# A change to a kernel

A Trainium2 kernel in raw Bass. Each change is traced through the code before it is run; then its result is given, and at the end why.

## The inputs

From the reference program:

~~~python
kernel_name = 'mk_adaln_d1_jaxref_r8_02bd31'
~~~

The reference program's inputs, by name, type and shape:

~~~text
L0_attn_x: float32 [8, 512, 128]
L0_attn_Wq: float32 [128, 128]
L0_attn_Wk: float32 [128, 128]
L0_attn_Wv: float32 [128, 256]
L0_attn_Wg: float32 [128, 256]
L0_attn_gk_w1: float32 [128, 16]
L0_attn_gk_w2: float32 [16, 128]
L0_attn_gk_b: float32 [128]
L0_attn_Wo: float32 [256, 128]
L0_attn_rms_w: float32 [64]
L0_ffn_router_w: float32 [8, 128]
L0_ffn_w1: float32 [8, 512, 128]
L0_ffn_w2: float32 [8, 128, 512]
L0_c: float32 [8, 128]
L0_wmod: float32 [128, 768]
~~~

## The kernel

This version passes the check below. Parts that the changes do not touch are left out, as marked.

~~~python
from contextlib import ExitStack
import numpy as np
import concourse.bass as bass
from concourse import mybir
F32 = mybir.dt.float32
F32R = mybir.dt.float32r
I32, U32 = mybir.dt.int32, mybir.dt.uint32
ALU = mybir.AluOpType
ACT = mybir.ActivationFunctionType
AX = mybir.AxisListType
P = 128
B, T, D = 8, 512, 128
H, HK, HV = 4, 32, 64
DK, DV = H * HK, H * HV
LR = 16
C = T // P
SUB = 32
NS = P // SUB
E, HID = 8, 512
KH = HID // P
HB = 2
KB = KH // HB
EPS = 1e-5
GATE_NORM = 16.0
MODS = 6
N = B * T
TOP = 2
BT = 256
BH = BT // P
REG = N + BT
SPARE = E * REG
ROWS = SPARE + BT
RING = 4
NBLK = (TOP * N + E * (BT - 1)) // BT
TURN = 8
EARLY = B - 2
EB = 16
LATE = NBLK - EB
assert EB % TURN == 0 and EB * BT <= TOP * T * EARLY - E * (BT - 1) + BT - 1
TURNS = (LATE - 2) // TURN
HELD = 5
CLASSES = 3
VE = CLASSES * E
SNAPS = sorted({EARLY - 1, B - 3, B - 2, B - 1})
CLOSED = [(TOP * T * (B - 2 + k) + E * (BT - 1)) // BT for k in range(CLASSES - 1)]
WARM = (12, 0)
RW = D + 2
KW = NS * (P + SUB)
LW = P + E
def build_program(nc, x, cT, wmod, wq, wk, wvg, gk_w1, gk_w2, gk_b, wo, rms_w, rwT, w1T, w2T, out):
    rows_dram = nc.dram_tensor("expert_rows", (ROWS, RW), F32, kind="Internal").ap()
    y_dram = nc.dram_tensor("expert_out", (TOP * N, D), F32, kind="Internal").ap()
    gate_dram = nc.dram_tensor("gate_rows", (1, B * 2 * D), F32, kind="Internal").ap()
    with ExitStack() as ctx:
        def sb(name, shape, dt=F32):
            return ctx.enter_context(nc.sbuf_tensor(name, shape, dt))
        def bank(name):
            return ctx.enter_context(nc.psum_tensor(name, [P, 512], F32))
        def sem(name):
            return ctx.enter_context(nc.semaphore(name))
# ... lines 61 to 64 left out
        X = sb("X", [P, B, C, D])
# ... lines 66 to 71 left out
        XR = [sb(f"XR{r}", [P, BH, RW]) for r in range(RING)]
# ... lines 73 to 76 left out
        G = [sb(f"G{u}", [P, KH, BT]) for u in range(2)]
        YS = [sb(f"YS{r}", [P, BH, D]) for r in range(TURN)]
        a_ctx = ExitStack()
        def sa(name, shape, dt=F32):
            return a_ctx.enter_context(nc.sbuf_tensor(name, shape, dt))
        CT = sa("CT", [P, B])
# ... lines 83 to 88 left out
        RmsW = sa("RmsW", [P, 1])
        Causal = sa("Causal", [P, P])
        Earlier = sa("Earlier", [P, P])
        Ones = sa("Ones", [P, P])
        HeadMask = sa("HeadMask", [P, H, HV])
        IotaE = sa("IotaE", [P, E])
        EpsC = sa("EpsC", [P, 1])
        Place = sa("Place", [P, B, TOP, C], I32)
        RegE = sa("RegE", [P, E])
        Jn = sa("Jn", [P, NBLK])
        SC = sa("SC", [P, 4, B])
        SilC = sa("SilC", [P, B])
        Cols = sa("Cols", [P, 4, B])
        WoB = sa("WoB", [P, 2, D])
        St6 = sa("St6", [P, 2, C, 6])
        Pad = sa("Pad", [P, 1])
        MV = sa("MV", [P, 2, C, 2])
        LnV, Rstd = sa("LnV", [P, 2, C]), sa("Rstd", [P, 2, C])
        Nmr = sa("Nmr", [P, C])
        Xh = sa("Xh", [P, C, D])
        HT = sa("HT", [P, T])
        H2T = sa("H2T", [P, T])
        Rl, Ln1 = sa("Rl", [P, T]), sa("Ln1", [P, T])
        Cum = sa("Cum", [P, C, NS, SUB])
        Dif = sa("Dif", [P, T])
        EK, EQ = sa("EK", [P, T]), sa("EQ", [P, T])
        Fx, Fe = sa("Fx", [P, C, NS, NS]), sa("Fe", [P, C, NS, NS])
        Fst = sa("Fst", [P, C, NS])
        Decay = sa("Decay", [P, C])
        KT = sa("KT", [P, C, KW])
        KE = sa("KE", [P, C - 1, NS, SUB])
        QE = sa("QE", [P, T])
        QB = sa("QB", [P, H, T])
        QS = sa("QS", [P, C - 1, NS, SUB])
        VG = sa("VG", [P, C, DV])
        Sg = [sa(f"Sg{u}", [P, C, DV]) for u in range(2)]
        KEt = sa("KEt", [P, 3, P])
        PT = [sa(f"PT{i}", [P, H, P]) for i in range(2)]
        S = [sa(f"S{c}", [P, DV]) for c in range(3)]
        Stmp = sa("Stmp", [P, 2, DV])
        Sgn = Stmp[0:B].rearrange("p a v -> p (a v)").rearrange("p (j d) -> p j d", j=4)
        O = sa("O", [P, C, DV])
        Ms = sa("Ms", [P, 2, C * H])
        OT = sa("OT", [P, 2, T])
# ... lines 133 to 136 left out
        H2 = sa("H2", [P, C, D])
        HR = [sa(f"HR{u}", [P, TOP, C, RW]) for u in range(2)]
# ... lines 139 to 161 left out
        Y = sb("Y", [P, B, TOP, C, D])
# ... lines 163 to 174 left out
        CNT = C * E
        def is_early(j):
            return isinstance(j, int) and j < EB
        def slot_of(j, r):
            return j if is_early(j) else r
        def slot_free(eng, j, r, turn):
            if not is_early(j):
                wait(eng, f"ysc{r}", (turn - EB // TURN + 1) * (16 * BH))
        def bank_x(j, r):
            return ((psK, psS1) if is_early(j) else (psK, psT))[r % 2]
        def bank_h(j, r):
            return (pjA, pjB) if is_early(j) or r % 2 else (psS0, psS1)
        def bank_y(j, r):
            return psD if is_early(j) or r % 2 else psO
        names = ("c_in wmod_in gl_in proj_in attn_in w1_in w2_in xin0 xin1 xin2 ident_a ident const hmask count0 "
                 "silu_act silu_dve cols_ps cols rows_all_ps rows_all rows_ab rows_mul rows_fin gate_row gate "
                 "wgl_ps wgl neg_b wo_fin bn1 mv1 lnv1 rstd1 nmr xhat1 xT1 hT gl_ps relu gl_sb ex1 ln1 cum dif fd "
                 "expk expq fx q_ps k_ps vg_ps vg sg khat koff ke qe qblk qs ket_ps ket ds_ps dt_ps s_st s_tmp "
                 "sc_ps pt o_ps sq o_sb ms lnms rms onrm oT_ps oT wo_b at_ps x2 bn2 mv2 lnv2 rstd2 xhat2 xT2 h2T "
                 "lg_ps row_h row_id top at sel2 sel carry count pos_ps slot place2 slotu sh ex sum w01 scat0 scat1 held "
                 "w_lo steps table0 cnt_ps cnt_sb table tab_row tab_e pad_at padrow pads "
                 "xt_ps xt_hi xt_lo w1_b h_ps gelu y_ps ys ids xblk0 xblk1 xblk2 xblk3 "
                 "ysc0 ysc1 ysc2 ysc3 ysc4 ysc5 ysc6 ysc7 ysc8 ysum ygb yfin out_dma ").split()
        names += [f"y_in{b}" for b in range(B)]
        s = {n: sem(n) for n in names}
        def wait(eng, name, value):
            if isinstance(value, int) and value <= 0:
                return
            eng.wait_ge(s[name], value)
        block = ctx.enter_context(nc.Block())
        def last(b):
            return b == B - 1
        def part(piece, which):
            return lambda b, u: piece(b, u, which)
        def pipeline(eng, order, turns, drain, extra, **piece):
            steps = [(word.split(":")[0], int(word.split(":")[1])) for word in order.split()]
            assert sorted(n for n, k in steps) == sorted(piece)
            rest = []
            for t in range(-max(k for n, k in steps), B - min(k for n, k in steps)):
                for name, k in steps:
                    if 0 <= t + k < B:
                        if t < turns:
                            piece[name](t + k, (t + k) % 2)
                        else:
                            rest.append((name, t + k))
            done = [word.split(":") for word in drain.split() if ":" in word]
            assert sorted(rest) == sorted((name, int(b)) for name, b in done)
            for word in drain.split():
                if ":" in word:
                    name, b = word.split(":")
                    piece[name](int(b), int(b) % 2)
                else:
                    extra(word)
        def block_pipeline(a, b, c):
            def step(j, r, turn, rest):
                if rest >= 2:
                    a(j + 2, (r + 2) % TURN, turn + (r + 2) // TURN)
                if rest >= 1:
                    b(j + 1, (r + 1) % TURN, turn + (r + 1) // TURN)
                c(j, r, turn)
            def early(word):
                if word == "fill":
                    a(0, 0, 0)
                    a(1, 1, 0)
                    b(0, 0, 0)
                    return
                first, _, end = word.partition("-")
                for j in range(int(first), int(end or first) + 1):
                    step(j, j % TURN, j // TURN, 2)
            return step, early
        def run_blocks(eng, step, then=lambda j: None):
            with eng.Fori(0, TURNS) as i:
                for r in range(TURN):
                    step(i * TURN + (EB + r), r, i + EB // TURN, 2)
            for j in range(EB + TURNS * TURN, NBLK):
                step(j, j % TURN, j // TURN, NBLK - 1 - j)
                then(j)
        def nothing(j, r, turn):
            pass
# ... lines 254 to 278 left out
            def first_row(j):
                return sp.value_load(Tab[0:1, 0, j:j + 1] if isinstance(j, int) else Tab[0:1, 0, bass.ds(j, 1)], min_val=0, max_val=SPARE)
            def load(at, r):
                sp.dma_start(XR[r][:], rows_dram[bass.ds(at, BT), :].rearrange("(j p) d -> p j d", p=P)).then_inc(s[f"xblk{r}"], 16)
            def next_load(j, r):
                wait(sp, "xt_ps", j + (1 - RING))
                wait(sp, "ids", j + (1 - RING))
                load(first_row(j), r)
# ... lines 287 to 303 left out
            def results(blocks):
                for r in range(TURN):
                    sp.wait_ge(s[f"ysc{r}"], 16 * BH * (1 + sum(j % TURN == r for j in range(EB, blocks))))
                sp.wait_ge(s[f"ysc{TURN}"], 16 * BH * (EB - TURN))
            yv = y_dram.rearrange("(b p n) d -> p b (n d)", p=P, b=B)
            def fetch(b):
                sp.dma_start(Y[:, b, :, :, :].rearrange("p k c d -> p (k c d)"), yv[:, b, :]).then_inc(s[f"y_in{b}"], 16)
            ov = out.rearrange("b (c p) d -> p b c d", p=P)
            def store(b):
                sp.wait_ge(s["yfin"], b + 1)
                sp.dma_start(ov[:, b, :, :], X[:, b, :, :]).then_inc(s["out_dma"], 16)
# ... lines 315 to 365 left out
            def carry_wait():
                nc.gpsimd.tensor_tensor(PadP[:], IdRw[:, 0:1], IdRw[:, 0:1], ALU.mult).then_inc(s["held"], 1)
# ... lines 368 to 379 left out
            def c(j, r, turn):
                wait(pool, "held", j + B - 1 if isinstance(j, int) and j < HELD else j + B)
                wait(pool, "ys", j * BH + BH)
                carry_wait()
                to = slot_of(j, r)
                for half in range(BH):
                    nc.gpsimd.indirect_dma_start(
                        y_dram, bass.IndirectOffsetOnAxis(ap=Ids[to][:, half, 0:1], axis=0), YS[to][:, half, :], None,
                        bounds_check=TOP * N - 1, oob_is_err=False).then_inc(s[f"ysc{min(to, TURN)}"], 16)
# ... lines 389 to 392 left out
        def _(act):
            loaded = []
            def table(name):
                if loaded != [name]:
                    loaded[:] = [name]
                    nc.scalar.preload_act_table_set(name)
            LOG, SILU, GELU = "natural_log_exp_and_others", "silu_and_others", "gelu_and_others"
# ... lines 400 to 402 left out
            act.wait_ge(s["silu_act"], 1)
            nc.scalar.activation(SC[:, 1, :], SC[:, 0, :], ACT.Exp, scale=-1.0).then_inc(s["silu_act"], 1)
            act.wait_ge(s["silu_act"], 2)
            nc.scalar.activation(SC[:, 2, :], SC[:, 1, :], ACT.Ln, bias=1.0).then_inc(s["silu_act"], 1)
            act.wait_ge(s["silu_dve"], 1)
            nc.scalar.activation(SC[:, 3, :], SC[:, 3, :], ACT.Exp).then_inc(s["silu_act"], 1)
            def setup():
                act.wait_ge(s["cols_ps"], 1)
                for j in range(4):
                    nc.scalar.activation(Cols[:, j, :], bSetup[:, j * B:(j + 1) * B], ACT.Identity, bias=float(j % 2)).then_inc(s["cols"], 1)
                act.wait_ge(s["rows_all_ps"], 1)
                nc.scalar.copy(Wmod[0:B, 0:2 * D], bRows[0:B, 0:2 * D]).then_inc(s["rows_all"], 1)
                act.wait_ge(s["wgl_ps"], 1)
                nc.scalar.copy(Wgl[:], bWgl[:, 0:DK]).then_inc(s["wgl"], 1)
            def root(b, k, mv, lnv, out):
                table(LOG)
                if b == 0:
                    act.wait_ge(s["const"], 1)
                wait(act, mv, C * b + C)
                nc.scalar.activation(LnV[:, k, :], MV[:, k, :, 1], ACT.Ln, bias=EpsC[:]).then_inc(s[lnv], 1)
                wait(act, lnv, b + 1)
                nc.scalar.activation(Rstd[:, k, :], LnV[:, k, :], ACT.Exp, scale=-0.5).then_inc(s[out], 1)
            def r1(b, u):
                root(b, 0, "mv1", "lnv1", "rstd1")
            def r2(b, u):
                root(b, 1, "mv2", "lnv2", "rstd2")
            def n1(b, u):
                wait(act, "nmr", b + 1)
                wait(act, "xT1", b)
                for c in range(C):
                    ins = nc.scalar.activation(Xh[:, c, :], X[:, b, c, :], ACT.Identity, scale=Rstd[:, 0, c:c + 1], bias=Nmr[:, c:c + 1])
                ins.then_inc(s["xhat1"], 1)
                if b == 0:
                    setup()
            def ht(b, u):
                if b == 0:
                    act.wait_ge(s["cols"], 4)
                wait(act, "xT1", b + 1)
                wait(act, "gl_ps", b)
                wait(act, "q_ps", b)
                wait(act, "k_ps", b)
                wait(act, "vg_ps", C * b)
                nc.scalar.activation(HT[:], bXT[:], ACT.Identity, scale=Cols[:, 1, b:b + 1],
                                     bias=Cols[:, 0, b:b + 1]).then_inc(s["hT"], 1)
            def rl(b, u):
                wait(act, "gl_ps", b + 1)
                wait(act, "cum", C * b)
                wait(act, "neg_b", 1)
                nc.scalar.activation(Rl[:], bGl[:], ACT.Relu, bias=NegGb[:], scale=-1.0).then_inc(s["relu"], 1)
            def ab(b, u):
                wait(act, "gl_ps", b + 1)
                wait(act, "cum", C * b)
                nc.scalar.activation(Ln1[:], bGl[:], ACT.Abs, bias=Gb[:]).then_inc(s["gl_sb"], 1)
            def ex(b, u):
                table(LOG)
                wait(act, "gl_sb", b + 1)
                nc.scalar.activation(Ln1[:], Ln1[:], ACT.Exp, scale=-1.0).then_inc(s["ex1"], 1)
            def ln(b, u):
                table(LOG)
                wait(act, "ex1", b + 1)
                nc.scalar.activation(Ln1[:], Ln1[:], ACT.Ln, bias=1.0).then_inc(s["ln1"], 1)
            def ek(b, u):
                table(LOG)
                wait(act, "dif", b + 1)
                wait(act, "khat", b)
                nc.scalar.activation(EK[:], Dif[:], ACT.Exp, scale=1.0 / GATE_NORM).then_inc(s["expk"], 1)
            def eq(b, u):
                table(LOG)
                wait(act, "dif", b + 1)
                wait(act, "qe", b)
                nc.scalar.activation(EQ[:], Dif[:], ACT.Exp, scale=-1.0 / GATE_NORM).then_inc(s["expq"], 1)
            def fx(b, u):
                table(LOG)
                wait(act, "fd", 2 * b + 2)
                wait(act, "koff", 3 * b)
                wait(act, "ke", b)
                wait(act, "qs", b)
                wait(act, "s_st", 3 * b)
                nc.scalar.activation(Fe[:], Fx[:], ACT.Exp, scale=1.0 / GATE_NORM).then_inc(s["fx"], 1)
                nc.scalar.activation(Fst[:], Cum[:, :, :, SUB // 2 - 1], ACT.Exp, scale=-1.0 / GATE_NORM).then_inc(s["fx"], 1)
                nc.scalar.activation(Decay[:], Cum[:, :, NS - 1, SUB - 1], ACT.Exp, scale=-1.0 / GATE_NORM).then_inc(s["fx"], 1)
            def qb(b, u):
                wait(act, "qe", b + 1)
                wait(act, "sc_ps", C * b)
                for h in range(H):
                    nc.scalar.activation(QB[:, h, :], QE[:], ACT.Copy, scale=HeadMask[:, h, 0:1]).then_inc(s["qblk"], 1)
            def vg(b, u, c):
                wait(act, "vg_ps", C * b + c + 1)
                wait(act, "o_ps", C * (b - 1) + c + 1)
                wait(act, "ds_ps" if c < 2 else "dt_ps", b if c < 3 else 0)
                nc.scalar.copy(VG[:, c, :], bV[c][:, 0:DV]).then_inc(s["vg"], 1)
            def sg(b, u, c):
                table(SILU)
                wait(act, "vg_ps", C * b + c + 1)
                wait(act, "o_sb", 2 * (b - 2) + c // 2 + 1)
                nc.scalar.activation(Sg[u][:, c, :], bV[c][:, DV:], ACT.Silu).then_inc(s["sg"], 1)
            def kev(b, u):
                wait(act, "ket_ps", b + 1)
                wait(act, "ds_ps", b)
                wait(act, "dt_ps", b)
                nc.scalar.copy(KEt[:], bKet[:, 0:3 * P].rearrange("p (c k) -> p c k", c=3)).then_inc(s["ket"], 1)
            def sq(b, u, half):
                wait(act, "o_ps", C * b + 2 * half + 2)
                wait(act, "ms", b)
                if b == 0:
                    act.wait_ge(s["gate_row"], 16)
                nc.scalar.activation(Sq[:, 2 * half:2 * half + 2, :], bO[half][:].rearrange("p (c v) -> p c v", c=2),
                                     ACT.Square).then_inc(s["sq"], 1)
            def rm(b, u):
                table(LOG)
                wait(act, "ms", b + 1)
                nc.scalar.activation(Ms[:, 1, :], Ms[:, 0, :], ACT.Ln, scale=1.0 / HV, bias=EpsC[:]).then_inc(s["lnms"], 1)
                wait(act, "lnms", b + 1)
                nc.scalar.activation(Ms[:, 1, :], Ms[:, 1, :], ACT.Exp, scale=-0.5).then_inc(s["rms"], 1)
            def ot(b, u, j):
                wait(act, "oT_ps", 2 * b + j + 1)
                wait(act, "at_ps", b)
                nc.scalar.copy(OT[:, j, :], bOT[j][:]).then_inc(s["oT"], 1)
            def h2t(b, u):
                wait(act, "xT2", b + 1)
                wait(act, "lg_ps", 2 * b)
                nc.scalar.activation(H2T[:], bH2T[:], ACT.Identity, scale=Cols[:, 3, b:b + 1],
                                     bias=Cols[:, 2, b:b + 1]).then_inc(s["h2T"], 1)
            def be(b, u, j):
                wait(act, "lg_ps", 2 * b + j + 1)
                if j == 0:
                    wait(act, f"scat{u}", (b - u) * (16 * TOP * C // 2))
                h2 = bLg[j][:, 0:2 * LW].rearrange("p (o c w) -> p o c w", o=1, c=2)[:, :, :, 0:D].to_broadcast([P, TOP, 2, D])
                nc.scalar.copy(HR[u][:, :, 2 * j:2 * j + 2, 0:D], h2).then_inc(s["row_h"], 1)
                if j == 1:
                    nc.scalar.copy(HR[u][:, :, :, D:D + 1].rearrange("p k c o -> p k (c o)").bitcast(I32), Place[:, b, :, :]).then_inc(s["row_id"], 1)
            def sex(b, u):
                table(LOG)
                wait(act, "sh", b + 1)
                wait(act, "w01", b)
                nc.scalar.activation(Ex[:], Sh[:], ACT.Exp).then_inc(s["ex"], 1)
            def b(j, r, turn):
                for n in range(HB):
                    k = slice(n * KB, (n + 1) * KB)
                    table(GELU)
                    wait(act, "h_ps", j * HB + (n + 1))
                    if n == 0:
                        wait(act, "y_ps", j - 1)
                    nc.scalar.activation(G[r % 2][:, k, :], bank_h(j, r)[n][:].rearrange("p (k t) -> p k t", k=KB),
                                         ACT.Gelu).then_inc(s["gelu"], 1)
            def a(j, r, turn):
                wait(act, "xt_ps", j + 1)
                wait(act, "h_ps", j * HB - HB)
                nc.scalar.copy(XThi[r % 2][:], bank_x(j, r)[:, 0:BT]).then_inc(s["xt_hi"], 1)
            def c(j, r, turn):
                wait(act, "y_ps", j + 1)
                slot_free(act, j, r, turn)
                wait(act, "ids", j + 1)
                to = slot_of(j, r)
                y = bank_y(j, r)[:, 0:BT].rearrange("p (h d) -> p h d", h=BH)
                for half in range(BH):
                    nc.scalar.activation(YS[to][:, half, :], y[:, half, :], ACT.Copy,
                                         scale=Ids[to][:, half, 1:2].bitcast(F32)).then_inc(s["ys"], 1)
            step, early_blocks = block_pipeline(a, b, c)
            def weights(j):
                act.wait_ge(s["tab_e"], 1)
                at = act.value_load(Tab[0:1, 1, j:j + 1], min_val=0, max_val=E - 1)
                nc.scalar.copy(W1b[j][:], W1[:, bass.ds(at, 1), :, :].rearrange("p o a n -> p (o a) n")).then_inc(s["w1_b"], 1)
            def early(word):
                if word in ("weights0", "weights1"):
                    weights(int(word[-1]))
                elif word == "fill_a":
                    a(0, 0, 0)
                    a(1, 1, 0)
                elif word == "fill_b":
                    b(0, 0, 0)
                else:
                    early_blocks(word)
            pipeline(act, (
                "ek:0 rm:-1 vg1:0 eq:0 sg0:0 ot0:-1 ot1:-1 kev:0 qb:0 sg1:0 vg2:0 sg2:0 sg3:0 ht:1 r2:-1 r1:2 "
                "ab:1 rl:1 ex:1 ln:1 h2t:-1 vg3:0 be0:-1 be1:-1 sq0:0 n1:2 sq1:0 vg0:1 fx:1 sex:-1"),
                     B - 1, (
                "ek:7 rm:6 vg1:7 eq:7 sg0:7 ot0:6 ot1:6 kev:7 qb:7 sg1:7 vg2:7 sg2:7 sg3:7 r2:6 weights0 h2t:6 "
                "vg3:7 weights1 be0:6 be1:6 sq0:7 sq1:7 fill_a sex:6 rm:7 fill_b 0 1 ot0:7 ot1:7 2 r2:7 3 4 "
                "h2t:7 5 be0:7 be1:7 sex:7 6-15"), early,
                     r1=r1, n1=n1, ht=ht, rl=rl, ab=ab, ex=ex, ln=ln, ek=ek, eq=eq, fx=fx, qb=qb, kev=kev,
                     vg0=part(vg, 0), vg1=part(vg, 1), vg2=part(vg, 2), vg3=part(vg, 3),
                     sg0=part(sg, 0), sg1=part(sg, 1), sg2=part(sg, 2), sg3=part(sg, 3),
                     sq0=part(sq, 0), sq1=part(sq, 1), rm=rm, ot0=part(ot, 0), ot1=part(ot, 1),
                     r2=r2, h2t=h2t, be0=part(be, 0), be1=part(be, 1), sex=sex)
            run_blocks(act, step)
        @block.vector
        def _(dve):
            v = nc.vector
            dve.wait_ge(s["silu_act"], 3)
            v.scalar_tensor_tensor(SC[:, 3, :], CT[:], 0.0, SC[:, 2, :], ALU.min, ALU.subtract).then_inc(s["silu_dve"], 1)
            dve.wait_ge(s["silu_act"], 4)
            v.tensor_tensor(SilC[:], CT[:], SC[:, 3, :], ALU.mult).then_inc(s["silu_dve"], 1)
            dve.wait_ge(s["silu_dve"], 2)
            def setup():
                v.memset(HeadMask[:], 0.0).then_inc(s["hmask"], 1)
                dve.wait_ge(s["hmask"], 1)
                for h in range(H):
                    v.memset(HeadMask[h * HK:(h + 1) * HK, h, :], 1.0).then_inc(s["hmask"], 1)
                dve.wait_ge(s["gl_in"], 48)
                v.tensor_scalar(NegGb[:], Gb[:], -1.0, None, ALU.mult).then_inc(s["neg_b"], 1)
                dve.wait_ge(s["rows_all"], 1)
                gates, sg, ab = RowsAll, Sgn[:, 0:2, :], Sgn[:, 2:4, :]
                v.tensor_scalar(sg, gates, 0.0, 2.0, ALU.is_ge, ALU.mult).then_inc(s["rows_ab"], 1)
                v.tensor_scalar(ab, gates, -1.0, None, ALU.mult).then_inc(s["rows_ab"], 1)
                dve.wait_ge(s["rows_ab"], 2)
                v.scalar_tensor_tensor(ab, gates, 0.25, ab, ALU.max, ALU.max).then_inc(s["rows_mul"], 1)
                dve.wait_ge(s["rows_mul"], 1)
                v.scalar_tensor_tensor(gates, sg, -1.0, ab, ALU.add, ALU.mult).then_inc(s["rows_fin"], 1)
                dve.wait_ge(s["const"], 11)
                v.tensor_copy(Count[0:1, :, C:], RegE[0:1, :].rearrange("p (e o) -> p e o", o=1)).then_inc(s["count0"], 1)
                dve.wait_ge(s["hmask"], 1 + H)
                dve.wait_ge(s["count0"], 1)
            def low(n):
                dve.wait_ge(s["w1_in"], 16)
                e = slice(2 * n, 2 * n + 2)
                v.tensor_copy(W1[:, e, 0, :], W1[:, e, 1, :].bitcast(F32)).then_inc(s["w_lo"], 1)
                dve.wait_ge(s["w_lo"], 2 * n + 1)
                v.tensor_tensor(W1[:, e, 1, :], W1[:, e, 1, :].bitcast(F32), W1[:, e, 0, :].bitcast(F32), ALU.subtract).then_inc(s["w_lo"], 1)
            def stats(b, k, bn, mv):
                for c in range(C):
                    v.bn_stats(St6[:, k, c, :], X[:, b, c, :]).then_inc(s[bn], 1)
                wait(dve, bn, C * b + C)
                v.memset(Pad[:], 0.0)
                for c in range(C):
                    v.bn_aggr(MV[:, k, c, :], St6[:, k, c, :]).then_inc(s[mv], 1)
            def st1(b, u):
                dve.wait_ge(s[f"xin{b}" if b < 2 else "xin2"], 16)
                stats(b, 0, "bn1", "mv1")
            def nb(b, u):
                wait(dve, "rstd1", b + 1)
                wait(dve, "xhat1", b)
                v.scalar_tensor_tensor(Nmr[:], MV[:, 0, :, 0], -1.0, Rstd[:, 0, :], ALU.mult, ALU.mult).then_inc(s["nmr"], 1)
                if b == 0:
                    setup()
            def st2(b, u):
                wait(dve, "x2", b + 1)
                v.memset(Pad[:], 0.0)
                stats(b, 1, "bn2", "mv2")
            def n2(b, u):
                wait(dve, "rstd2", b + 1)
                wait(dve, "xT2", b)
                for c in range(C):
                    v.tensor_scalar(H2[:, c, :], X[:, b, c, :], MV[:, 1, c, 0:1], Rstd[:, 1, c:c + 1],
                                    ALU.subtract, ALU.mult).then_inc(s["xhat2"], 1)
            def scan(b, u):
                wait(dve, "ln1", b + 1)
                wait(dve, "relu", b + 1)
                wait(dve, "fx", 3 * b)
                for c in range(C):
                    t = slice(c * P, (c + 1) * P)
                    v.tensor_tensor_scan(Cum[:, c, :, :].rearrange("p i s -> p (i s)"), Ln1[:, t], Rl[:, t], 0.0,
                                         ALU.add, ALU.add).then_inc(s["cum"], 1)
                if 0 < b <= 4:
                    low(b - 1)
            ref = Cum[:, :, :, SUB // 2 - 1:SUB // 2]
            def dif(b, u):
                wait(dve, "cum", C * b + C)
                wait(dve, "expk", b)
                wait(dve, "expq", b)
                v.tensor_tensor(Dif[:].rearrange("p (n s) -> p n s", s=SUB), Cum[:].rearrange("p c i s -> p (c i) s"),
                                ref.rearrange("p c i o -> p (c i) o").to_broadcast([P, C * NS, SUB]), ALU.subtract).then_inc(s["dif"], 1)
            def fd(b, u):
                wait(dve, "cum", C * b + C)
                wait(dve, "fx", 3 * b)
                src = ref.rearrange("p c i o -> p c (i o)")
                v.tensor_tensor(Fx[:, :, 0:3, :], src.rearrange("p c (o i) -> p c o i", o=1).to_broadcast([P, C, 3, NS]),
                                ref[:, :, 1:NS, :].to_broadcast([P, C, 3, NS]), ALU.subtract).then_inc(s["fd"], 1)
                v.tensor_tensor(Fx[:, :, 3, :], src, Cum[:, :, NS - 1, SUB - 1:SUB].to_broadcast([P, C, NS]), ALU.subtract).then_inc(s["fd"], 1)
            kdiag = KT[:].rearrange("p c (i w) -> p c i w", w=P + SUB)[:, :, :, 0:SUB]
            def khat(b, u):
                wait(dve, "k_ps", b + 1)
                wait(dve, "expk", b + 1)
                wait(dve, "sc_ps", C * b)
                v.tensor_tensor(kdiag, bK[:].rearrange("p (c i s) -> p c i s", c=C, i=NS),
                                EK[:].rearrange("p (c i s) -> p c i s", c=C, i=NS), ALU.mult).then_inc(s["khat"], 1)
            def kt(b, u):
                wait(dve, "khat", b + 1)
                wait(dve, "fx", 3 * b + 1)
                for i in range(1, NS):
                    v.tensor_tensor(KT[:, :, i * P:i * P + i * SUB].rearrange("p c (j s) -> p c j s", s=SUB), kdiag[:, :, 0:i, :],
                                    Fe[:, :, i - 1, 0:i].rearrange("p c (j o) -> p c j o", o=1).to_broadcast([P, C, i, SUB]),
                                    ALU.mult).then_inc(s["koff"], 1)
            def ke(b, u):
                wait(dve, "khat", b + 1)
                wait(dve, "fx", 3 * b + 1)
                wait(dve, "ket_ps", b)
                v.tensor_tensor(KE[:], kdiag[:, 0:C - 1], Fe[:, 0:C - 1, NS - 1, :].rearrange("p c (j o) -> p c j o", o=1).to_broadcast([P, C - 1, NS, SUB]),
                                ALU.mult).then_inc(s["ke"], 1)
            def qe(b, u):
                wait(dve, "wo_fin", 1)
                wait(dve, "q_ps", b + 1)
                wait(dve, "expq", b + 1)
                wait(dve, "qblk", H * b)
                v.scalar_tensor_tensor(QE[:], bQ[:], float(HK ** -0.5), EQ[:], ALU.mult, ALU.mult).then_inc(s["qe"], 1)
            def qs(b, u):
                wait(dve, "qe", b + 1)
                wait(dve, "fx", 3 * b + 2)
                wait(dve, "o_ps", C * b)
                v.tensor_tensor(QS[:], QE[:, P:].rearrange("p (c i s) -> p c i s", c=C - 1, i=NS),
                                Fst[:, 1:, :].rearrange("p c (i o) -> p c i o", o=1).to_broadcast([P, C - 1, NS, SUB]),
                                ALU.mult).then_inc(s["qs"], 1)
            hm = HeadMask[:].rearrange("p h v -> p (h v)")
            cm = Causal[:].rearrange("p (o t) -> p o t", o=1).to_broadcast([P, H, P])
            def mk(b, u, c):
                wait(dve, "sc_ps", C * b + c + 1)
                wait(dve, "o_ps", C * b + c - 1)
                v.tensor_tensor(PT[c % 2][:], bSc[c][:].rearrange("p (h t) -> p h t", h=H), cm,
                                ALU.mult).then_inc(s["pt"], 1)
            def sta(b, u):
                wait(dve, "ds_ps", b + 1)
                wait(dve, "dt_ps", b + 1)
                wait(dve, "o_ps", C * b - 2)
                v.tensor_tensor(S[0][:], bDs[:, 0:DV], hm, ALU.mult).then_inc(s["s_st"], 1)
                for c in (1, 2):
                    v.tensor_tensor(Stmp[:, c - 1, :], bDs[:, DV:2 * DV] if c == 1 else bDt[:, 0:DV], hm,
                                    ALU.mult).then_inc(s["s_tmp"], 1)
            def stb(b, u):
                wait(dve, "fx", 3 * b + 3)
                wait(dve, "o_ps", C * b)
                for c in (1, 2):
                    wait(dve, "s_tmp", 2 * b + c)
                    wait(dve, "s_st", 3 * b + c)
                    v.scalar_tensor_tensor(S[c][:], S[c - 1][:], Decay[:, c:c + 1], Stmp[:, c - 1, :],
                                           ALU.mult, ALU.add).then_inc(s["s_st"], 1)
            def gt(b, u, half):
                wait(dve, "sq", 2 * b + half + 1)
                wait(dve, "sg", C * b + 2 * half + 2)
                wait(dve, "oT_ps", 2 * b)
                c = slice(2 * half, 2 * half + 2)
                v.tensor_tensor(O[:, c, :], bO[half][:].rearrange("p (c v) -> p c v", c=2), Sg[u][:, c, :], ALU.mult).then_inc(s["o_sb"], 1)
            def ms(b, u):
                wait(dve, "sq", 2 * b + 2)
                v.tensor_reduce(Ms[:, 0, :], Sq[:].rearrange("p c (h v) -> p (c h) v", h=H), axis=AX.X, op=ALU.add).then_inc(s["ms"], 1)
            def on(b, u):
                wait(dve, "o_sb", 2 * b + 2)
                wait(dve, "rms", b + 1)
                v.tensor_tensor(O[:].rearrange("p c (h v) -> p (c h) v", h=H), O[:].rearrange("p c (h v) -> p (c h) v", h=H),
                                Ms[:, 1, :].rearrange("p (n o) -> p n o", o=1).to_broadcast([P, C * H, HV]), ALU.mult).then_inc(s["onrm"], 1)
            def wob(b, u):
                wait(dve, "wo_fin", 1)
                wait(dve, "gate", 16)
                wait(dve, "at_ps", b)
                v.tensor_tensor(WoB[:], Wo[:], Gate[:, b, 0, :].rearrange("p (o d) -> p o d", o=1).to_broadcast([P, 2, D]),
                                ALU.mult).then_inc(s["wo_b"], 1)
            def x2(b, u):
                wait(dve, "at_ps", b + 1)
                v.tensor_tensor(X[:, b, :, :], bPr[:].rearrange("p (c d) -> p c d", c=C), X[:, b, :, :], ALU.add).then_inc(s["x2"], 1)
# ... lines 751 to 770 left out
            def rs(b, u):
                wait(dve, "top", C * b + C)
                wait(dve, "ex", b)
                v.tensor_tensor(Sh[:], Top[:], Top[:, :, 0:1].to_broadcast([P, C, E]), ALU.subtract).then_inc(s["sh"], 1)
# ... lines 775 to 804 left out
            def link(ins):
                chain[0] += 1
                ins.then_inc(s["table"], 1)
                dve.wait_ge(s["table"], chain[0])
            def early_table():
                dve.wait_ge(s["xT1"], B)
# ... lines 811 to 841 left out
            def took_blocks():
                took, before = NbE[:, 3, :], NbE[:, 4, :]
                steps()
                link(v.tensor_scalar(took, NbE[:, 2, :], float(EB), None, ALU.min))
                link(v.tensor_tensor(before, NbE[:, 2, :], NbE[:, 1, :], ALU.subtract))
                link(v.tensor_scalar(before, before, float(EB), None, ALU.min))
                link(v.tensor_tensor(took, took, before, ALU.subtract))
            def late_counts():
                dve.wait_ge(s["sc_ps"], C * B)
                above, many, ends = Ve[:, 0, :], Ve[:, 1, :], Ve[:, 2, :]
                link(v.tensor_scalar(CnI[:, 0, :], Cn[:].rearrange("p k e -> p (k e)"), float(BT - 1), None, ALU.add))
# ... lines 853 to 860 left out
            def over_late(a):
                return a.rearrange("p (o v) -> p o v", o=1).to_broadcast([P, LATE, VE])
            def late_experts():
                jn = Jn[:, 0:LATE].rearrange("p (j o) -> p j o", o=1).to_broadcast([P, LATE, VE])
                link(v.tensor_tensor(Le[:, 0, :, :], over_late(Ve[:, 2, :]), jn, ALU.is_le))
                link(v.tensor_tensor(Le[:, 1, :, :], Le[:, 0, :, :], over_late(Step[:, 1, :]), ALU.mult))
                link(v.tensor_reduce(Bl[:, 0, :], Le[:, 1, :, :], axis=AX.X, op=ALU.add))
                v.tensor_copy(Tab[:, 1, EB:], Bl[:, 0, :]).then_inc(s["tab_e"], 1)
            def late_rows():
                link(v.tensor_tensor(Le[:, 0, :, :], Le[:, 0, :, :], over_late(Ve[:, 3, :]), ALU.mult))
                link(v.tensor_reduce(Bl[:, 1, :], Le[:, 0, :, :], axis=AX.X, op=ALU.add))
                link(v.tensor_scalar(Bl[:, 2, :], Jn[:, 0:LATE], float(BT), Ve[:, 0, 0:1], ALU.mult, ALU.add))
                link(v.tensor_tensor(Bl[:, 3, :], Bl[:, 1, :], Bl[:, 2, :], ALU.add))
                v.tensor_scalar(Tab[:, 0, EB:], Bl[:, 3, :], float(SPARE), None, ALU.min).then_inc(s["tab_row"], 1)
                dve.wait_ge(s["tab_e"], 2)
            def a(j, r, turn):
# ... lines 877 to 884 left out
                wait(dve, "xt_hi", j + 1)
                v.tensor_tensor(XTlo[r % 2][:], bank_x(j, r)[:, 0:BT], XThi[r % 2][:].bitcast(F32), ALU.subtract).then_inc(s["xt_lo"], 1)
            step, early_blocks = block_pipeline(a, nothing, nothing)
            def early(word):
                if word == "table":
                    early_table()
                elif word == "table1":
                    early_rows()
                elif word == "took":
                    took_blocks()
                elif word == "table2":
                    late_counts()
                elif word == "table3":
                    late_experts()
                elif word == "table4":
                    late_rows()
                else:
                    early_blocks(word)
            pipeline(dve, (
                "qe:0 qs:0 st1:2 kt:0 x2:-1 st2:-1 mk0:0 sta:0 mk1:0 n2:-1 stb:0 wob:0 mk2:0 nb:2 scan:1 fd:1 "
                "mk3:0 gt0:0 ra:-1 dif:1 rs:-1 gt1:0 ms:0 rd:-1 rc:-1 khat:1 on:0 ke:1"),
                     B - 1, (
                "qe:7 qs:7 kt:7 table x2:6 st2:6 mk0:7 sta:7 mk1:7 n2:6 stb:7 wob:7 mk2:7 table1 mk3:7 gt0:7 "
                "ra:6 rs:6 gt1:7 ms:7 fill rd:6 0 on:7 rc:6 1 took 2 x2:7 st2:7 3 n2:7 4 5 ra:7 rs:7 6 rc:7 rd:7 "
                "7 table2 8 table3 9 table4 10-15"), early,
                     st1=st1, nb=nb, scan=scan, dif=dif, fd=fd, khat=khat, kt=kt, ke=ke, qe=qe, qs=qs,
                     mk0=part(mk, 0), mk1=part(mk, 1), mk2=part(mk, 2), mk3=part(mk, 3), sta=sta, stb=stb,
                     gt0=part(gt, 0), gt1=part(gt, 1), ms=ms, on=on, wob=wob, x2=x2, st2=st2, n2=n2,
                     ra=ra, rs=rs, rc=rc, rd=rd)
            def combine(b):
                dve.wait_ge(s[f"y_in{b}"], 16)
                v.tensor_tensor(Y[:, b, 0, :, :], Y[:, b, 0, :, :], Y[:, b, 1, :, :], ALU.add).then_inc(s["ysum"], 1)
                dve.wait_ge(s["ysum"], b + 1)
                gb = Gate[:, b, 1, :].rearrange("p (o d) -> p o d", o=1).to_broadcast([P, C, D])
                v.tensor_tensor(Y[:, b, 0, :, :], Y[:, b, 0, :, :], gb, ALU.mult).then_inc(s["ygb"], 1)
                dve.wait_ge(s["ygb"], b + 1)
                v.tensor_tensor(X[:, b, :, :], Y[:, b, 0, :, :], X[:, b, :, :], ALU.add).then_inc(s["yfin"], 1)
            def then(j):
                if 0 <= j - (NBLK - 5) < 5:
                    combine(j - (NBLK - 5))
            run_blocks(dve, step, then)
            for b in range(5, B):
                combine(b)
        @block.tensor
        def _(pe):
            mm = nc.tensor.matmul
            def warm(n):
                for i in range(n):
                    mm(bWarm[:, 0:P], Id, Id, start=True, stop=True)
# ... lines 934 to 946 left out
            def T1(b, u):
                wait(pe, "ket", b)
                wait(pe, "xhat1", b + 1)
                for c in range(C):
                    ins = nc.tensor.transpose(bXT[:, c * P:(c + 1) * P], Xh[:, c, :], Id)
                ins.then_inc(s["xT1"], 1)
            def gl(b, u):
                wait(pe, "pt", C * b - 3)
                if b == 0:
                    pe.wait_ge(s["cols"], 4)
                    pe.wait_ge(s["rows_all"], 1)
                    pe.wait_ge(s["wgl"], 1)
                wait(pe, "hT", b + 1)
                mm(bGl[:], Wgl[:], HT[:], start=True, stop=True).then_inc(s["gl_ps"], 1)
            def q(b, u):
                wait(pe, "relu", b + 1)
                wait(pe, "gl_sb", b + 1)
                pe.wait_ge(s["proj_in"], 48)
                wait(pe, "hT", b + 1)
                mm(bQ[:], Wq[:], HT[:], start=True, stop=True).then_inc(s["q_ps"], 1)
            def k(b, u):
                if b > 0:
                    wait(pe, "pt", C * (b - 1) + 3)
                wait(pe, "row_h", 2 * b - 3)
                wait(pe, "at", C * (b - 2) + 2)
                pe.wait_ge(s["proj_in"], 48)
                wait(pe, "hT", b + 1)
                mm(bK[:], Wk[:], HT[:], start=True, stop=True).then_inc(s["k_ps"], 1)
            def vp(b, u, c):
# ... lines 976 to 978 left out
                elif c == 1:
                    wait(pe, "sq", 2 * b - 1)
                    wait(pe, "o_sb", 2 * b - 1)
                elif c == 2:
                    wait(pe, "pt", C * b - 2)
                else:
                    wait(pe, "vg", C * b + 1)
# ... lines 986 to 989 left out
            def ket(b, u):
                wait(pe, "hT", b + 1)
                wait(pe, "sq", 2 * b)
                wait(pe, "o_sb", 2 * b)
                wait(pe, "ke", b + 1)
                for c in range(C - 1):
                    ins = nc.tensor.transpose(bKet[:, c * P:(c + 1) * P], KE[:, c, :, :].rearrange("p i s -> p (i s)"), Id)
                ins.then_inc(s["ket_ps"], 1)
            def score(b, u, c):
                if c == 0:
                    wait(pe, "qe", b + 1)
                elif c == 1:
                    wait(pe, "vg", C * b + 3)
                    wait(pe, "sg", C * b + 3)
                elif c == 2:
                    wait(pe, "khat", b + 1)
                    wait(pe, "x2", b)
                else:
                    wait(pe, "s_tmp", 2 * b + 2)
# ... lines 1009 to 1011 left out
                for i in range(NS):
                    t0 = c * P + i * SUB
                    ins = mm(ps[:, :, i, :], KT[:, c, i * P:(i + 1) * P], QB[:, :, t0:t0 + SUB], start=True, stop=True)
                ins.then_inc(s["sc_ps"], 1)
            def ds(b, u):
                wait(pe, "oT", 2 * b - 1)
                wait(pe, "ket", b + 1)
                wait(pe, "vg", C * b + 2)
                for c in range(2):
                    ins = mm(bDs[:, c * DV:(c + 1) * DV], KEt[:, c, :], VG[:, c, :], start=True, stop=True)
                ins.then_inc(s["ds_ps"], 1)
            def dt(b, u):
                wait(pe, "pt", C * b)
                wait(pe, "ket", b + 1)
                wait(pe, "vg", C * b + 3)
                mm(bDt[:, 0:DV], KEt[:, 2, :], VG[:, 2, :], start=True, stop=True).then_inc(s["dt_ps"], 1)
            def carried(b, u, c):
                if c == 2:
                    wait(pe, "hT", min(b + 2, B))
                    wait(pe, "ket", b + 1)
                wait(pe, "qs", b + 1)
                wait(pe, "s_st", 3 * b + c)
                mm(bO[c // 2][:, c % 2 * DV:(c % 2 + 1) * DV], QS[:, c - 1, :, :].rearrange("p i s -> p (i s)"), S[c - 1][:],
                   start=(c < 3), stop=False, skip_group_check=True)
            def within(b, u, c):
                if c == 0:
                    wait(pe, "vg", C * b + 2)
                    wait(pe, "sg", C * b + 2)
                wait(pe, "pt", C * b + c + 1)
                wait(pe, "vg", C * b + c + 1)
                for h in range(H):
                    o = bO[c // 2][:, c % 2 * DV + h * HV:c % 2 * DV + (h + 1) * HV]
                    ins = mm(o, PT[c % 2][:, h, :], VG[:, c, h * HV:(h + 1) * HV],
                             start=(c == 0), stop=(c == 0 or h == H - 1), skip_group_check=True)
                ins.then_inc(s["o_ps"], 1)
            def to(b, u, j):
                if j == 0:
# ... lines 1049 to 1051 left out
                else:
                    wait(pe, "khat", min(b + 2, B))
                    wait(pe, "row_h", 2 * b - 1)
                    wait(pe, "at", C * b - 2)
                wait(pe, "onrm", b + 1)
                for c in range(C):
                    ins = nc.tensor.transpose(bOT[j][:, c * P:(c + 1) * P], O[:, c, j * P:(j + 1) * P], Id)
                ins.then_inc(s["oT_ps"], 1)
            def pr(b, u):
                wait(pe, "oT", 2 * b + 2)
                wait(pe, "wo_b", b + 1)
                wait(pe, "oT", 2 * b + 2)
                for c in range(C):
                    for j in range(2):
                        ins = mm(bPr[:, c * P:(c + 1) * P], OT[:, j, c * P:(c + 1) * P], WoB[:, j, :],
                                 start=(j == 0), stop=(j == 1))
                ins.then_inc(s["at_ps"], 1)
            def th2(b, u):
                wait(pe, "oT", 2 * b + 1)
                wait(pe, "s_tmp", 2 * min(b + 2, B) - 1)
                wait(pe, "xhat2", C * b + C)
                for c in range(C):
                    ins = nc.tensor.transpose(bH2T[:, c * P:(c + 1) * P], H2[:, c, :], Id)
                ins.then_inc(s["xT2"], 1)
            def lb(b, u, j):
                if j == 0:
                    wait(pe, "pt", min(C * b + 7, C * B))
                    wait(pe, "x2", b + 1)
                else:
                    wait(pe, "h2T", b + 1)
                wait(pe, "attn_in", 64)
                wait(pe, "h2T", b + 1)
                for c in range(2):
                    t = (2 * j + c) * P
                    ins = mm(bLg[j][:, c * LW:(c + 1) * LW], H2T[:, t:t + P], IdRw[:], start=True, stop=True)
                ins.then_inc(s["lg_ps"], 1)
            def pos(b, u):
                wait(pe, "row_h", 2 * b + 2)
                wait(pe, "at", C * b + C)
                wait(pe, "count", b + 1)
                if b in SNAPS:
                    mm(bPos[:, CNT:CNT + E], Ones[:], Count[:, :, C], start=True, stop=True).then_inc(s["cnt_ps"], 1)
                mm(bPos[:, 0:C * E], Earlier[:], Sel[:, :, 1:], start=True, stop=False)
                mm(bPos[:, 0:C * E], Ones[:], Count[:, :, 0:C], start=False, stop=True).then_inc(s["pos_ps"], 1)
            def expert(j):
                at = Tab[0:1, 1, j:j + 1] if isinstance(j, int) else Tab[0:1, 1, bass.ds(j, 1)]
                return pe.value_load(at, min_val=0, max_val=E - 1)
            def a(j, r, turn):
                wait(pe, f"xblk{r % RING}", turn * (16 * TURN // RING) + 16 * (r // RING + 1))
                wait(pe, "xt_lo", j - 1)
                for half in range(BH):
                    ins = nc.tensor.transpose(bank_x(j, r)[:, half * P:(half + 1) * P], XR[r % RING][:, half, 0:D], Id)
                ins.then_inc(s["xt_ps"], 1)
# ... lines 1105 to 1131 left out
            def early(word):
                if word == "fill":
                    pe.wait_ge(s["tab_e"], 1)
                    pe.wait_ge(s["w2_in"], 16)
                    pe.wait_ge(s["pt"], C * B)
                    pe.wait_ge(s["vg"], C * B)
                    pe.wait_ge(s["sg"], C * B)
                    pe.wait_ge(s["sq"], 2 * B - 1)
                    pe.wait_ge(s["o_sb"], 2 * B - 1)
                    pe.wait_ge(s["s_tmp"], 2 * B)
                    warm(8)
# ... lines 1143 to 1160 left out
            pe.wait_ge(s["tab_e"], 2)
            pe.wait_ge(s["x2"], B)
            pe.wait_ge(s["oT"], 2 * B)
            pe.wait_ge(s["row_h"], 2 * B)
            run_blocks(pe, step)
_INS = ["x", "cT", "wmod", "wq", "wk", "wvg", "gk_w1", "gk_w2", "gk_b", "wo", "rms_w", "rwT", "w1T", "w2T"]
def kernel(**inputs):
# ... lines 1168 to 1188 left out
    for name in _INS:
        a = np.ascontiguousarray(laid[name])
        arrays[f"in_{name}"] = a
        args.append(nc.dram_tensor(f"in_{name}", a.shape, mybir.dt.from_np(a.dtype), kind="ExternalInput").ap())
    args.append(nc.dram_tensor("out", (B, T, D), F32, kind="ExternalOutput").ap())
# ... lines 1194 to 1197 left out
~~~

## The check

Each version is built for the chip and then run in the instruction-level simulator with its race detector on. The run must end, and the outputs must be finite and agree with the reference within bounds. A version can fail by a data race, a semaphore race, a deadlock, NaN or inf, wrong values, a read of memory that it has not written, or a refusal by the build. The simulator fills memory that was never written with NaN and refuses most reads of bytes that still belong to an earlier tile.

## Change 1, to the kernel above

~~~diff
--- before.py
+++ after.py
@@ -104,7 +104,7 @@
         Pad = sa("Pad", [P, 1])
         MV = sa("MV", [P, 2, C, 2])
         LnV, Rstd = sa("LnV", [P, 2, C]), sa("Rstd", [P, 2, C])
-        Nmr = sa("Nmr", [P, C])
+        Nmr = sa("Nmr", [P, 2, C])
         Xh = sa("Xh", [P, C, D])
         HT = sa("HT", [P, T])
         H2T = sa("H2T", [P, T])
@@ -190,7 +190,7 @@
                  "silu_act silu_dve cols_ps cols rows_all_ps rows_all rows_ab rows_mul rows_fin gate_row gate "
                  "wgl_ps wgl neg_b wo_fin bn1 mv1 lnv1 rstd1 nmr xhat1 xT1 hT gl_ps relu gl_sb ex1 ln1 cum dif fd "
                  "expk expq fx q_ps k_ps vg_ps vg sg khat koff ke qe qblk qs ket_ps ket ds_ps dt_ps s_st s_tmp "
-                 "sc_ps pt o_ps sq o_sb ms lnms rms onrm oT_ps oT wo_b at_ps x2 bn2 mv2 lnv2 rstd2 xhat2 xT2 h2T "
+                 "sc_ps pt o_ps sq o_sb ms lnms rms onrm oT_ps oT wo_b at_ps x2 bn2 mv2 lnv2 rstd2 nmr2 xhat2 xT2 h2T "
                  "lg_ps row_h row_id top at sel2 sel carry count pos_ps slot place2 slotu sh ex sum w01 scat0 scat1 held "
                  "w_lo steps table0 cnt_ps cnt_sb table tab_row tab_e pad_at padrow pads "
                  "xt_ps xt_hi xt_lo w1_b h_ps gelu y_ps ys ids xblk0 xblk1 xblk2 xblk3 "
@@ -430,10 +430,16 @@
                 wait(act, "nmr", b + 1)
                 wait(act, "xT1", b)
                 for c in range(C):
-                    ins = nc.scalar.activation(Xh[:, c, :], X[:, b, c, :], ACT.Identity, scale=Rstd[:, 0, c:c + 1], bias=Nmr[:, c:c + 1])
+                    ins = nc.scalar.activation(Xh[:, c, :], X[:, b, c, :], ACT.Identity, scale=Rstd[:, 0, c:c + 1], bias=Nmr[:, 0, c:c + 1])
                 ins.then_inc(s["xhat1"], 1)
                 if b == 0:
                     setup()
+            def n2(b, u):
+                wait(act, "nmr2", b + 1)
+                wait(act, "xT2", b)
+                for c in range(C):
+                    ins = nc.scalar.activation(H2[:, c, :], X[:, b, c, :], ACT.Identity, scale=Rstd[:, 1, c:c + 1], bias=Nmr[:, 1, c:c + 1])
+                ins.then_inc(s["xhat2"], 1)
             def ht(b, u):
                 if b == 0:
                     act.wait_ge(s["cols"], 4)
@@ -575,12 +581,12 @@
                     early_blocks(word)
             pipeline(act, (
                 "ek:0 rm:-1 vg1:0 eq:0 sg0:0 ot0:-1 ot1:-1 kev:0 qb:0 sg1:0 vg2:0 sg2:0 sg3:0 ht:1 r2:-1 r1:2 "
-                "ab:1 rl:1 ex:1 ln:1 h2t:-1 vg3:0 be0:-1 be1:-1 sq0:0 n1:2 sq1:0 vg0:1 fx:1 sex:-1"),
+                "n2:-1 ab:1 rl:1 ex:1 ln:1 h2t:-1 vg3:0 be0:-1 be1:-1 sq0:0 n1:2 sq1:0 vg0:1 fx:1 sex:-1"),
                      B - 1, (
-                "ek:7 rm:6 vg1:7 eq:7 sg0:7 ot0:6 ot1:6 kev:7 qb:7 sg1:7 vg2:7 sg2:7 sg3:7 r2:6 weights0 h2t:6 "
-                "vg3:7 weights1 be0:6 be1:6 sq0:7 sq1:7 fill_a sex:6 rm:7 fill_b 0 1 ot0:7 ot1:7 2 r2:7 3 4 "
+                "ek:7 rm:6 vg1:7 eq:7 sg0:7 ot0:6 ot1:6 kev:7 qb:7 sg1:7 vg2:7 sg2:7 sg3:7 r2:6 n2:6 weights0 h2t:6 "
+                "vg3:7 weights1 be0:6 be1:6 sq0:7 sq1:7 fill_a sex:6 rm:7 fill_b 0 1 ot0:7 ot1:7 2 r2:7 n2:7 3 4 "
                 "h2t:7 5 be0:7 be1:7 sex:7 6-15"), early,
-                     r1=r1, n1=n1, ht=ht, rl=rl, ab=ab, ex=ex, ln=ln, ek=ek, eq=eq, fx=fx, qb=qb, kev=kev,
+                     r1=r1, n1=n1, n2=n2, ht=ht, rl=rl, ab=ab, ex=ex, ln=ln, ek=ek, eq=eq, fx=fx, qb=qb, kev=kev,
                      vg0=part(vg, 0), vg1=part(vg, 1), vg2=part(vg, 2), vg3=part(vg, 3),
                      sg0=part(sg, 0), sg1=part(sg, 1), sg2=part(sg, 2), sg3=part(sg, 3),
                      sq0=part(sq, 0), sq1=part(sq, 1), rm=rm, ot0=part(ot, 0), ot1=part(ot, 1),
@@ -632,19 +638,17 @@
             def nb(b, u):
                 wait(dve, "rstd1", b + 1)
                 wait(dve, "xhat1", b)
-                v.scalar_tensor_tensor(Nmr[:], MV[:, 0, :, 0], -1.0, Rstd[:, 0, :], ALU.mult, ALU.mult).then_inc(s["nmr"], 1)
+                v.scalar_tensor_tensor(Nmr[:, 0, :], MV[:, 0, :, 0], -1.0, Rstd[:, 0, :], ALU.mult, ALU.mult).then_inc(s["nmr"], 1)
                 if b == 0:
                     setup()
             def st2(b, u):
                 wait(dve, "x2", b + 1)
                 v.memset(Pad[:], 0.0)
                 stats(b, 1, "bn2", "mv2")
-            def n2(b, u):
+            def nb2(b, u):
                 wait(dve, "rstd2", b + 1)
-                wait(dve, "xT2", b)
-                for c in range(C):
-                    v.tensor_scalar(H2[:, c, :], X[:, b, c, :], MV[:, 1, c, 0:1], Rstd[:, 1, c:c + 1],
-                                    ALU.subtract, ALU.mult).then_inc(s["xhat2"], 1)
+                wait(dve, "xhat2", b)
+                v.scalar_tensor_tensor(Nmr[:, 1, :], MV[:, 1, :, 0], -1.0, Rstd[:, 1, :], ALU.mult, ALU.mult).then_inc(s["nmr2"], 1)
             def scan(b, u):
                 wait(dve, "ln1", b + 1)
                 wait(dve, "relu", b + 1)
@@ -901,15 +905,15 @@
                 else:
                     early_blocks(word)
             pipeline(dve, (
-                "qe:0 qs:0 st1:2 kt:0 x2:-1 st2:-1 mk0:0 sta:0 mk1:0 n2:-1 stb:0 wob:0 mk2:0 nb:2 scan:1 fd:1 "
+                "qe:0 qs:0 st1:2 kt:0 x2:-1 st2:-1 mk0:0 sta:0 mk1:0 nb2:-1 stb:0 wob:0 mk2:0 nb:2 scan:1 fd:1 "
                 "mk3:0 gt0:0 ra:-1 dif:1 rs:-1 gt1:0 ms:0 rd:-1 rc:-1 khat:1 on:0 ke:1"),
                      B - 1, (
-                "qe:7 qs:7 kt:7 table x2:6 st2:6 mk0:7 sta:7 mk1:7 n2:6 stb:7 wob:7 mk2:7 table1 mk3:7 gt0:7 "
-                "ra:6 rs:6 gt1:7 ms:7 fill rd:6 0 on:7 rc:6 1 took 2 x2:7 st2:7 3 n2:7 4 5 ra:7 rs:7 6 rc:7 rd:7 "
+                "qe:7 qs:7 kt:7 table x2:6 st2:6 mk0:7 sta:7 mk1:7 nb2:6 stb:7 wob:7 mk2:7 table1 mk3:7 gt0:7 "
+                "ra:6 rs:6 gt1:7 ms:7 fill rd:6 0 on:7 rc:6 1 took 2 x2:7 st2:7 3 nb2:7 4 5 ra:7 rs:7 6 rc:7 rd:7 "
                 "7 table2 8 table3 9 table4 10-15"), early,
                      st1=st1, nb=nb, scan=scan, dif=dif, fd=fd, khat=khat, kt=kt, ke=ke, qe=qe, qs=qs,
                      mk0=part(mk, 0), mk1=part(mk, 1), mk2=part(mk, 2), mk3=part(mk, 3), sta=sta, stb=stb,
-                     gt0=part(gt, 0), gt1=part(gt, 1), ms=ms, on=on, wob=wob, x2=x2, st2=st2, n2=n2,
+                     gt0=part(gt, 0), gt1=part(gt, 1), ms=ms, on=on, wob=wob, x2=x2, st2=st2, nb2=nb2,
                      ra=ra, rs=rs, rc=rc, rd=rd)
             def combine(b):
                 dve.wait_ge(s[f"y_in{b}"], 16)
@@ -1069,7 +1073,7 @@
             def th2(b, u):
                 wait(pe, "oT", 2 * b + 1)
                 wait(pe, "s_tmp", 2 * min(b + 2, B) - 1)
-                wait(pe, "xhat2", C * b + C)
+                wait(pe, "xhat2", b + 1)
                 for c in range(C):
                     ins = nc.tensor.transpose(bH2T[:, c * P:(c + 1) * P], H2[:, c, :], Id)
                 ins.then_inc(s["xT2"], 1)
~~~

### Trace

1. The hunks in order.
 - `Nmr` goes from `[P, C]` to `[P, 2, C]`, which adds 16 bytes per partition.
 - The semaphore `nmr2` is added.
 - On the Scalar engine, `n1` reads `Nmr[:, 0, ...]`. A new `n2` reads X, `Rstd[:, 1]` and `Nmr[:, 1]`, writes H2, and increments `xhat2` once per batch.
 - The Scalar order gains `n2:-1`, `n2:6` and `n2:7`.
 - On the Vector engine, `nb` writes `Nmr[:, 0, :]`. The old `n2` becomes `nb2`, which waits on `rstd2` and `xhat2`, writes `Nmr[:, 1, :]` and increments `nmr2`.
 - The Vector order has `nb2` wherever `n2` stood.
 - On the Tensor engine, `th2` waits for `xhat2` at `b + 1` instead of `C * b + C`.

2. Shapes and legality. `Nmr[:, 1, :]` is [P, 4], and so are `MV[:, 1, :, 0]` and `Rstd[:, 1, :]`. The scale and bias slices `[:, 1, c:c + 1]` are [P, 1]. The Trainium skill page on ScalarE gives ACTIVATE as `func(scale * in + bias)` with per-partition pointer operands, so x·rstd + (−mean·rstd) equals the old (x − mean)·rstd up to rounding. All operands lie in SBUF. Growth is 16 bytes, so no space sum is needed.

3. Is every byte that `n2` reads already written? For b=0, `nb2(0)` waits `rstd2 >= 1`, which the Scalar `root` raises after Exp writes `Rstd[:, 1, :]`. It then writes Nmr row 1 and raises `nmr2` to 1. `n2(0)` waits `nmr2 >= 1`, and that one wait also covers the Rstd read on its own engine, because the Vector engine had already seen `rstd2`. X[:, 0] comes from `x2(0)`. `st2` waited on semaphore `x2` before its statistics, so the same chain covers X. These reads are supplied.

4. Can a later write overtake a read? `n2(b)` overwrites H2 after `wait(act, "xT2", b)`, the completion of `th2(b-1)`. `nb2(b)` overwrites Nmr row 1 after `wait(dve, "xhat2", b)`, which is raised by the last activation of `n2(b-1)`. The Trainium skill describes the Scalar queue as strict FIFO, so the last of four is the right place for the increment. `Rstd[:, 1]` for b+1 is written after `mv2` reaches 4(b+1)+4, and `nb2(b)` precedes those aggregations. No overtaking write appears.

5. Do the counts for `xhat2` agree? There is one increment per batch, giving 1 after b=0, 4 after b=3 and 8 after b=7. `th2` waits for b+1, so 1, 4 and 8. `nb2` waits for b. The totals match in the printed lines.

6. Removed wait: the Vector engine no longer waits `xT2 >= b`. In the printed Vector pieces that wait guarded only the H2 overwrite, and it moved with the write to the Scalar `n2`.

7. Steady loop, middle trip t=3. The Scalar engine runs `r2(2)`, `r1(5)`, `n2(2)`, `ab(4)`, `rl(4)`. `n2(2)` needs `nmr2 >= 3`, that is `nb2(2)`, which comes after `mk0(3)`, `sta(3)` and `mk1(3)` on the Vector engine. Those need scores 0 and 1 and `ds_ps`/`dt_ps` for batch 3. Their printed Scalar inputs are `vg1`, `vg2`, `sg2` and `kev` of batch 3, all earlier than `n2(2)` in the order. A Tensor order placing `q(4)`, which waits for `relu`, ahead of those scores would close a cycle. That order is left out (as is part of `score`), so this question stays undecided.

8. Drain, batch 6. The Scalar engine has `... sg3:7 r2:6 n2:6 weights0`. The Vector engine has `kt:7 table x2:6 st2:6 mk0:7 sta:7 mk1:7 nb2:6`. No expert block word precedes `nb2:6`, and `r2:6` precedes `n2:6`. The inside of `table` (`early_table`) is partly left out, but its printed wait is `xT1 >= B`. Nothing printed there depends on `n2:6`.

9. Drain, batch 7. The Scalar words are `... fill_a sex:6 rm:7 fill_b 0 1 ot0:7 ot1:7 2 r2:7 n2:7 3 4 h2t:7 ...`. The Vector words are `fill rd:6 0 on:7 rc:6 1 took 2 x2:7 st2:7 3 nb2:7 4 5 ...`. Between `st2:7` and `nb2:7` stands block word `3`. What does it wait for? `early("3")` runs `step(3, 3, 0, 2)`. Since rest is 2, it calls `a(5, ...)`; the Vector b and c are `nothing`. Vector `a(5)` contains `wait(dve, "xt_hi", j + 1)`, so it needs `xt_hi >= 6`.

10. How far is `xt_hi` when the Scalar engine reaches `n2:7`? Each Scalar `a` increments it once. `fill_a` runs a(0) and a(1), giving 2. `fill_b` runs only b(0). Words `0`, `1` and `2` run a(2), a(3) and a(4), giving 3, 4 and 5. Then come `r2:7` and `n2:7`. The sixth increment belongs to a(5), inside Scalar word `3`, after `n2:7`.

11. `n2:7` begins with `wait(act, "nmr2", 8)`. The eighth increment of `nmr2` comes from Vector `nb2(7)`, after Vector word `3`. The cycle is:
 - The Scalar engine stands at `n2:7` waiting for `nmr2 >= 8`.
 - `nb2:7` is behind Vector `a(5)`.
 - Vector `a(5)` waits for `xt_hi >= 6`.
 - The increment to 6 is behind `n2:7` on the Scalar engine.

 Could another increment open it? The only printed producer of `xt_hi` is Scalar `a`, and the only producer of `nmr2` is `nb2`. Each engine passes its waits in its own program order, so neither can skip ahead.

12. Was the cycle there before the change? Formerly the Scalar engine went `2 r2:7 3 4 h2t:7`. `r2:7` needs only `mv2 >= 32` from `st2:7`, which stands before Vector word `3`. Scalar word `3` then supplied `xt_hi = 6`, the Vector engine passed word `3` and ran its own `n2:7`, and `h2t:7` came after word `4`, which supplies `xt_hi = 7`. The new Scalar wait ahead of word `3` is what closes the loop.

13. Weighing. Data ordering, counts, shapes and operands of the moved normalisation hold in the printed lines. The steady-loop question of step 7 is open and only possible. The cycle of steps 9 to 11 depends on no timing and uses only printed waits and drain words, so it is met on every schedule. The forecast is that the run stops in the drain, with the Scalar engine held on `nmr2` and the Vector engine on `xt_hi`.

Verdict before the run: it deadlocks (chance of passing: 3 in 100).

### Result

The version deadlocked.

~~~text
DeadlockException: Deadlock detected!
simulate(): machine quiescent with 7 timeline(s) still parked — deadlock:
  Core 0: DVE waits for ACT, ACT waits for DVE.
  The program has branches, so an instruction said to be still to come may never run.
  Core 0: DVE is stuck at I-4053 (TensorTensor, kernel.py:890): xt_hi (Sem220) is 5 and must be >= 6. ACT I-2261 (TensorCopy, kernel.py:557) would add 1, but comes 6 instructions after I-2254, where ACT is stuck; 25 more instructions would add to it.
  Core 0: ACT is stuck at I-2254 (EventSemaphore, just before kernel.py:441): nmr2 (Sem184) is 7 and must be >= 8. DVE I-4056 (TensorScalarPtr, kernel.py:651) would add 1, but comes 2 instructions after I-4053, where DVE is stuck.
  Core 0: PE is stuck at I-6492 (EventSemaphore, just before kernel.py:1121): xt_lo (Sem221) is 5 and must be >= 6. DVE I-4053 (TensorTensor, kernel.py:890) would add 1, but DVE is stuck at it; 25 more instructions would add to it.
  Core 0: SP is stuck at I-233 (TensorLoad, kernel.py:280): ids (Sem227) is 6 and must be >= 7. DVE I-4075 (TensorCopy, kernel.py:888) would add 1, but comes 8 instructions after I-4053, where DVE is stuck; 24 more instructions would add to it.
  Core 0: PL is stuck at I-910 (TensorTensor, kernel.py:367): ys (Sem226) is 6 and must be >= 8. ACT I-2270 (Activation, kernel.py:565) would add 1, but comes 12 instructions after I-2254, where ACT is stuck; 55 more instructions would add to it.
~~~

## Trying a fix

Steps 9 to 11 found it: DVE I-4053 holds at `xt_hi` 5 of 6, ACT I-2254 at `nmr2` 7 of 8. `nb2:7` must precede Vector word `3`. ACT has already passed `r2:7`, so moving `nb2:7` needs no further change to the Scalar order.

~~~diff
--- before.py
+++ after.py
@@ -910,5 +910,5 @@
                      B - 1, (
                 "qe:7 qs:7 kt:7 table x2:6 st2:6 mk0:7 sta:7 mk1:7 nb2:6 stb:7 wob:7 mk2:7 table1 mk3:7 gt0:7 "
-                "ra:6 rs:6 gt1:7 ms:7 fill rd:6 0 on:7 rc:6 1 took 2 x2:7 st2:7 3 nb2:7 4 5 ra:7 rs:7 6 rc:7 rd:7 "
+                "ra:6 rs:6 gt1:7 ms:7 fill rd:6 0 on:7 rc:6 1 took 2 x2:7 st2:7 nb2:7 3 4 5 ra:7 rs:7 6 rc:7 rd:7 "
                 "7 table2 8 table3 9 table4 10-15"), early,
                      st1=st1, nb=nb, scan=scan, dif=dif, fd=fd, khat=khat, kt=kt, ke=ke, qe=qe, qs=qs,
~~~

`nb2(7)` then needs only `rstd2` at 8 and `xhat2` at 7, both supplied before the stop, since ACT stands at `n2:7`. It raises `nmr2` to 8, and `n2:7` releases Scalar word `3`, which supplies `xt_hi` 6. Counts, space and the set of drain words stay unchanged. A use of `xhat2` in a left-out line, or a race later in the run, could still show, but the printed chains order the moved reads and writes. Chance of passing: 91 in 100.

The patched version passed the check.

The run confirms that the order `st2:7 nb2:7 3` ends and agrees with the reference; it was not run on a chip. The patch cures the fault and keeps the whole change. Vector word `3` now follows the wait for `rstd2` at 8. The cause's "`nb2:7` must precede Vector word `3`" is too strong: by the printed waits, Scalar `r2:7 3 n2:7 4` breaks the cycle too, though no run tested it.

## Why change 1 failed

Each engine passes its waits in its own program order, so an increment behind a stopped wait cannot arrive. The rule comes from the code and the message. The Trainium skill page on debugging hangs names unsatisfiable semaphore waits as a cause of hangs, so a chip would hang too (not run). Before the change, the Scalar engine reached its word `3` without needing anything that stood behind Vector word `3`.

The trace in hindsight. The forecast of a deadlock was right; steps 9 to 11 decided it.

Step 7 is incomplete where it says "Their printed Scalar inputs are `vg1`, `vg2`, `sg2` and `kev` of batch 3". `ds` also waits for `oT` at `2 * b - 1` = 5, from `ot0(2)`, and Vector `qe(3)` waits for `expq` at 4, from `eq(3)`. Both precede `n2(2)`.

Steps 7 and 8 rested partly on left-out lines: the Tensor order, part of `score`, and `early_table`. `nmr2` stood at 7, so batches 0 to 6 got past both places. The patched version passed, so no second fault showed.

To carry over. When work moves to another engine and leaves a new cross-engine wait, compare both engines' orders word by word, in the loop and in the drain. Check that no wait ahead of the producer needs, directly or through a third engine, an increment that comes after the new wait on the consumer's engine.
